# A change to a kernel

A Trainium2 kernel in raw Bass. Each change is traced through the code before it is run; then its result is given, and at the end why.

## The inputs

The reference program's inputs, by name, type and shape:

~~~text
L0_attn_hidden_states: float32 [2, 512, 256]
L0_attn_w_qkv: float32 [768, 256]
L0_attn_w_o: float32 [256, 256]
L0_ffn_wq: float32 [256, 2048]
L0_ffn_bq: float32 [2048]
L0_ffn_wk: float32 [256, 2048]
L0_ffn_bk: float32 [2048]
L0_ffn_wv: float32 [256, 2048]
L0_ffn_bv: float32 [2048]
L0_ffn_wo: float32 [2048, 256]
L0_ffn_bo: float32 [256]
L0_ffn_ln1_w: float32 [256]
L0_ffn_ln1_b: float32 [256]
L0_ffn_ln2_w: float32 [256]
L0_ffn_ln2_b: float32 [256]
L0_ffn_w_gate: float32 [256, 4]
L0_ffn_we1: float32 [4, 256, 256]
L0_ffn_be1: float32 [4, 256]
L0_ffn_we2: float32 [4, 256, 256]
L0_ffn_be2: float32 [4, 256]
L1_attn_norm_w: float32 [256]
L1_attn_in_proj_w: float32 [1024, 256]
L1_attn_conv_w: float32 [512, 1, 4]
L1_attn_conv_b: float32 [512]
L1_attn_x_proj_w: float32 [33, 512]
L1_attn_dt_w: float32 [512, 1]
L1_attn_dt_b: float32 [512]
L1_attn_A_log: float32 [512, 16]
L1_attn_D_param: float32 [512]
L1_attn_out_proj_w: float32 [256, 512]
L1_ffn_Wr: float32 [256, 8]
L1_ffn_Wg: float32 [8, 256, 256]
L1_ffn_Wu: float32 [8, 256, 256]
L1_ffn_Wd: float32 [8, 256, 256]
~~~

## The kernel

This version passes the check below. Parts that the changes do not touch are left out, as marked.

~~~python
from contextlib import ExitStack
import concourse.bass as bass
from concourse import mybir
ALU = mybir.AluOpType
ACT = mybir.ActivationFunctionType
AX = mybir.AxisListType
F32 = mybir.dt.float32
F32R = mybir.dt.float32r
BF16 = mybir.dt.bfloat16
U32 = mybir.dt.uint32
ds = bass.ds
P = 128
D = 256
KD = D // P
T = 1024
NT = T // P
B = 2
S = T // B
QT = S // P
EPS = 1e-5
A_H, A_HD = 16, 16
A_G = 4
A_GROUPS = A_H // A_G
A_STEPS = B * A_G * QT
B_H, B_HD = 16, 128
# ... lines 26 to 29 left out
DI = 512
KI = DI // P
NS = 16
TAPS = 4
class Order:
    def __init__(self, eng, sem, base=0):
        self.eng, self.sem, self.base, self.n = eng, sem, base, 0
    def mark(self, ins):
        ins.then_inc(self.sem, 1)
        self.n += 1
    def sync(self, behind=0):
        self.eng.wait_ge(self.sem, self.base + (self.n - behind))
def build_program(nc, a, out):
    top = ExitStack()
    with top:
        def sb(name, shape, dt=F32, ctx=top):
            return ctx.enter_context(nc.sbuf_tensor(name, shape, dt))
        sems = {}
        def sem(name):
            if name not in sems:
                sems[name] = top.enter_context(nc.semaphore(name))
            return sems[name]
        psum = top.enter_context(nc.psum_tensor("psum", [P, 8, 512], F32))
        bank = [psum[:, i, :] for i in range(8)]
        ident = sb("ident", [P, P])
# ... lines 55 to 58 left out
        res = sb("res", [P, NT, D])
        pre = sb("pre", [P, NT, D])
        nrm = sb("nrm", [P, NT, D])
        xT = sb("xT", [P, KD, T])
        xh, xl = sb("xh", [P, KD, T], F32R), sb("xl", [P, KD, T], F32R)
# ... lines 64 to 71 left out
        rmsw = sb("rmsw", [P, KD])
# ... lines 73 to 88 left out
        def norm_stats(v, own, t, src):
            own.mark(v.bn_stats(stats[:, t, :], src[:, t, :]))
            own.sync()
            own.mark(v.bn_aggr(mv[:, t, :], stats[:, t, :]))
        def norm_apply(v, own, k, src, dst, ready=None):
# ... lines 94 to 106 left out
        def transpose_tokens(pe, src, src_ready, done, kt_n=KD, base=0):
# ... lines 108 to 114 left out
        def evac_transposed(eng, which, done, ready, scale=None, bias=None):
            for half in range(2):
                eng.wait_ge(done, half * KD + which + 1)
                src = bank[half * KD + which][:, :]
                dst = xT[:, which, half * S:(half + 1) * S]
                w = scale[:, which:which + 1] if scale is not None else 1.0
                b = bias[:, which:which + 1] if bias is not None else 0.0
                if which == 0:
                    ins = eng.activation(dst, src, ACT.Identity, bias=b, scale=w)
                elif scale is None:
                    ins = eng.tensor_copy(dst, src)
                else:
                    ins = eng.tensor_scalar(dst, src, w, b, ALU.mult, ALU.add)
                ins.then_inc(ready, 1)
        lay = ExitStack()
        with lay:
# ... lines 131 to 144 left out
            HALF = A_STEPS // B
# ... lines 146 to 149 left out
            with nc.Block() as blk:
# ... lines 151 to 156 left out
                                         a["xT"][kt * P:(kt + 1) * P, half * S:(half + 1) * S]).then_inc(sem(f"a_x{half}"), 16)
# ... lines 158 to 169 left out
                def _(pe):
# ... lines 171 to 214 left out
                    def weigh(g, e):
                        b, i = e // QT, e % QT
                        wait_taken(g, A_G * e + A_G - 2)
                        wait_taken(g, A_G * e + A_G - 1)
# ... lines 219 to 225 stand in the diff
                                                val[b][:, j, 32 * h:32 * h + 32],
# ... lines 227 to 276 left out
                    with pe.Fori(0, A_GROUPS - 1) as g:
# ... lines 278 to 287 stand in the diff
                            ins = pe.matmul(bank[t % 4][:, 0:D], attT[:, g, t * P:(t + 1) * P], wo[:, g, :],
                                            start=(g == 0), stop=(g == A_GROUPS - 1))
# ... lines 290 to 293 left out
                def _(act):
# ... lines 295 to 298 left out
                    def group(g, last):
                        for s in range(A_STEPS + 2):
                            if s < A_STEPS:
# ... lines 302 to 305 left out
                                act.activation(pr[s % 3][:, 0:w], sc[s % 3][:, 0:w], ACT.Exp, bias=nmax[:, s:s + 1],
                                               scale=1.0, accum_out=ssum[:, s:s + 1]).then_inc(sem("a_exp"), 1)
                            if s == A_STEPS and not last:
                                take(qT[0][:, :], g * 5 + 5, q_scale)
                            if s >= 2 and on_act(s - 2):
                                w = (step(s - 2)[1] + 1) * P
                                act.wait_ge(sem("a_turned"), g * A_STEPS + (s - 1))
                                act.activation(prT[(s - 2) % (2 * A_G)][:, 0:w], tp[s % 2][:, 0:w],
                                               ACT.Copy).then_inc(sem("a_prT_act"), 1)
                            if s == HALF + 4:
                                take(rT[:, :], g * 5 + 4)
                            if s == A_STEPS and not last:
# ... lines 318 to 324 stand in the diff
                    take(qT[1][:, :], 3, q_scale)
                    with act.Fori(0, A_GROUPS - 1) as g:
# ... lines 327 to 329 left out
                    evac_transposed(act, 0, sem("a_turn2"), sem("a_xT"), ln1w, ln1b)
                @blk.vector
                def _(v):
# ... lines 333 to 342 left out
                    def widen(g, b):
                        cols = slice(b * HALF, (b + 1) * HALF)
# ... lines 345 to 353 left out
                                        rT[:, :], ALU.mult).then_inc(sem("a_out"), 1)
                    def group(g, last):
# ... lines 356 to 373 left out
                        if not last:
                            take_keys(1, g * 3 + 5)
# ... lines 376 to 381 stand in the diff
                    take(val[1][:, :, :].rearrange("p t d -> p (t d)"), 3)
                    with v.Fori(0, A_GROUPS - 1) as g:
# ... lines 384 to 406 left out
        lay = ExitStack()
        with lay:
# ... lines 409 to 426 left out
            with nc.Block() as blk:
# ... lines 428 to 445 left out
                def _(pe):
# ... lines 447 to 476 left out
                    def turn(h, s):
# ... lines 478 to 480 left out
                        for j in range(s % QT + 1):
                            ins = pe.transpose(tp[s % 2][:, j * P:(j + 1) * P], pr[s % 3][:, j * P:(j + 1) * P],
                                               ident[:, :])
                        ins.then_inc(sem("b_turned"), 1)
# ... lines 485 to 491 stand in the diff
                        ins.then_inc(sem("b_weighed"), 1)
                    def head(h, last):
# ... lines 494 to 511 left out
                    with pe.Fori(0, B_H - 1) as h:
# ... lines 513 to 519 stand in the diff
                        for h in range(B_H):
                            ins = pe.matmul(bank[t % 4][:, 0:D], attT[:, h, t * P:(t + 1) * P], wo[:, h, :],
# ... lines 522 to 526 left out
                def _(act):
# ... lines 528 to 531 left out
                                       ACT.Identity, bias=bv[:, ds(h, 1)]).then_inc(sem("b_out"), 1)
                    def head(h, last):
# ... lines 534 to 537 left out
                        for s in range(B_STEPS + 2):
                            if s < B_STEPS:
# ... lines 540 to 543 left out
                                act.activation(pr[s % 3][:, 0:w], sc[s % 3][:, 0:w], ACT.Exp, bias=nmax[:, s:s + 1],
                                               scale=1.0, accum_out=ssum[:, s:s + 1]).then_inc(sem("b_exp"), 1)
                            if s >= 2:
                                b, i = (s - 2) // QT, (s - 2) % QT
                                act.wait_ge(sem("b_turned"), h * B_STEPS + (s - 1))
                                act.activation(prT[b][:, 0:i + 1, i * P:(i + 1) * P],
                                               tp[s % 2][:, 0:(i + 1) * P].rearrange("p (j q) -> p j q", q=P),
                                               ACT.Copy).then_inc(sem("b_prT"), 1)
# ... lines 552 to 557 stand in the diff
                    evac_transposed(act, 0, sem("b_turn2"), sem("b_xT"), ln2w, ln2b)
                @blk.vector
                def _(v):
                    own = Order(v, sem("v_own_b"))
                    half = P // 2
# ... lines 563 to 623 left out
        def mixture(tag, experts, gated, init, k_norm):
# ... lines 625 to 628 left out
            with lay:
# ... lines 630 to 637 left out
                acc = sb(name + "acc", [P, NT, D], ctx=lay)
# ... lines 639 to 647 left out
                with nc.Block() as blk:
                    @blk.sync
                    def _(sp):
                        sp.dma_start(wr[:, :, :], a[name + "wr"].rearrange("(k p) e -> p k e", p=P)).then_inc(sem(name + "wr"), 16)
# ... lines 652 to 657 stand in the diff
                                sp.wait_ge(sem(name + "w_lo"), i * 4 + (k - 3))
# ... lines 659 to 683 left out
                                    pe.wait_ge(sem(name + "acc"), t - 3)
                                pe.matmul(down[t % 4][:, 0:D], combT[:, t * P:(t + 1) * P], b2[:, :],
                                          start=True, stop=True).then_inc(sem(name + "bias"), 1)
# ... lines 687 to 713 left out
                                    pe.wait_ge(sem(name + "acc"), i * (2 * NT) + (NT * (k + 1) + t - 3))
# ... lines 715 to 725 left out
                    def _(act):
# ... lines 727 to 743 left out
                        def pair(i, first=False, last=False):
                            for k in range(2):
# ... lines 746 to 755 left out
                                else:
                                    for mt in range(KF):
# ... lines 758 to 760 left out
                                        act.activation(hid[mt][:, :],
                                                       psum[:, 2 * mt:2 * mt + 2, :].rearrange("p b s -> p (b s)"), ACT.Gelu,
                                                       bias=b1[:, mt, ds(i * 2 + k, 1)]).then_inc(sem(name + "hid"), 1)
# ... lines 764 to 778 left out
                        pair(0, first=True, last=(pairs == 1))
                        if pairs > 2:
# ... lines 781 to 786 stand in the diff
                        pe8 = probs8[:, :, 0:experts]
                        def wide(x, n=experts):
# ... lines 789 to 849 left out
                        def split(i, n, src):
# ... lines 851 to 855 left out
                            v.tensor_tensor(hid_l[k][:, mt, c * S:(c + 1) * S], src, hi.bitcast(F32),
                                            ALU.subtract).then_inc(sem(name + "hid_lo"), 1)
                        route_shift()
                        for c in range(B):
                            half = slice(c * S, (c + 1) * S)
# ... lines 861 to 867 stand in the diff
                                    split(i, n, hid[n % 2][:, 0:S])
                                    if first and n == 0:
                                        route_softmax()
                                    if first and n == 1:
                                        route_top()
                                    if first and n == 2:
                                        route_weights()
                                    if first and n == 3:
                                        init(v, own, acc, down, sem(name + "bias"), sem(name + "acc"))
                            else:
                                if first:
                                    route_softmax()
                                    route_top()
                                for n in range(8):
                                    split(i, n, hid[n // 2 % 2][:, n % 2 * S:(n % 2 + 1) * S])
                                    if first and n == 5:
                                        route_weights()
                                if first:
                                    init(v, own, acc, down, sem(name + "bias"), sem(name + "acc"))
                            for k in range(2):
                                for t in range(NT):
                                    v.wait_ge(sem(name + "down"), i * (2 * NT) + (NT * k + t + 1))
                                    v.wait_ge(sem(name + "acc"), i * (2 * NT) + (NT * k + t + 1))
# ... lines 891 to 902 stand in the diff
                        def split_up(i, k):
                            pool.wait_ge(sem(name + "w_hi"), i * 4 + (1 + k))
                            pool.tensor_tensor(wup_l[k][:, :, :, :], up_in[k][:, 0:n_up, :, :],
                                               wup_h[k][:, :, :, :].bitcast(F32),
                                               ALU.subtract).then_inc(sem(name + "w_lo"), 1)
# ... lines 908 to 912 left out
                        def pair(i, last=False):
                            for k in range(2):
                                split_down(i, k)
                            if not last:
                                for k in range(2):
                                    split_up(i + 1, k)
# ... lines 919 to 924 left out
                        if k_norm == 7:
                            dst = out.rearrange("b s d -> (b s) d").rearrange("(t p) d -> p t d", p=P)
                            for half in range(2):
                                pool.wait_ge(sem(name + "normed"), 4 * (half + 1))
                                pool.dma_start(dst[:, 4 * half:4 * half + 4, :],
                                               res[:, 4 * half:4 * half + 4, :]).then_inc(sem("stored"), 16)
                            pool.wait_ge(sem("stored"), 32)
        def init_b(v, own, acc, down, bias, ready):
            for t in range(NT):
                own.mark(v.tensor_tensor(acc[:, t, :], res[:, t, :], pre[:, t, :], ALU.add))
            for t in range(NT):
# ... lines 936 to 953 stand in the diff
            dt = xin
            du = sb("c_du", [P, KI, T], ctx=lay)
            conv = [sb(f"c_conv{i}", [P, B, S], ctx=lay) for i in range(2)]
            bc_f = sb("c_bc_f", [2 * NS, T], ctx=lay)
# ... lines 958 to 1009 stand in the diff
                                  start=True, stop=True).then_inc(sem("c_bb"), 1)
                        pe.matmul(cb[u][:, :], sel[:, ds(n + NS, 1), :].rearrange("p a m -> p (a m)"), cols_b,
                                  start=True, stop=True).then_inc(sem("c_cb"), 1)
                    def total(b, n, stop=False):
                        for m in range(KI):
                            pe.wait_ge(sem("c_hc"), n * KI + (b * NS * KI + KI + m + 1))
                            pe.matmul(yacc[m][:, :], ident[:, :], hc[m][:, :], start=False,
                                      stop=stop).then_inc(sem("c_sum"), 1)
                    def two(b, j, last):
                        for u in range(2):
                            total(b, j * 2 + u, last and u == 1)
# ... lines 1021 to 1030 stand in the diff
                        spread(b, 0, 0)
# ... lines 1032 to 1034 left out
                                      stop=False).then_inc(sem("c_sum"), 1)
# ... lines 1036 to 1042 stand in the diff
                            pe.wait_ge(sem("c_pre"), t - 3)
# ... lines 1044 to 1047 left out
                    pe.wait_ge(sem("c_pre"), NT)
# ... lines 1049 to 1079 stand in the diff
                    def two(b, j, last):
                        for u in range(2):
                            for m in range(KI):
                                act.wait_ge(sem("c_scan"), j * (2 * KI) + (b * NS * KI + KI * u + m + 1))
                                act.wait_ge(sem("c_nega"), 1)
# ... lines 1085 to 1096 stand in the diff
                        two(b, NS // 2 - 1, True)
                    evac_transposed(act, 0, sem("c_turn2"), sem("c_xT2"))
# ... lines 1099 to 1119 stand in the diff
                        own.mark(v.tensor_scalar(conv[m % 2][:, :, :], xin[:, m, :, 0:S], cw[:, m, 0:1], cols[:, CB, m:m + 1],
                                                 ALU.mult, ALU.add))
                        for k in range(1, TAPS):
                            own.sync()
                            ins = v.scalar_tensor_tensor(out=conv[m % 2][:, :, :], in0=xin[:, m, :, k:k + S],
                                                         scalar=cw[:, m, k:k + 1], in1=conv[m % 2][:, :, :],
                                                         op0=ALU.mult, op1=ALU.add)
                            if k < TAPS - 1:
# ... lines 1128 to 1174 stand in the diff
                    def times_c(b, n, m, u):
                        done = b * NS * KI + m + 1
                        v.wait_ge(sem("c_scan"), n * KI + (KI + done))
                        if m == 0:
                            v.wait_ge(sem("c_cb"), n + (b * NS + 1))
                        v.wait_ge(sem("c_sum"), n * KI + (b * (NS + 1) * KI + m + 1))
                        v.tensor_tensor(hc[m][:, :], st[m][:, :], cb[u][:, :], ALU.mult).then_inc(sem("c_hc"), 1)
# ... lines 1182 to 1189 left out
                    for b in range(B):
                        with v.Fori(0, NS // 2) as j:
# ... lines 1192 to 1197 stand in the diff
                        v.wait_ge(sem("c_oproj"), t + 1)
                        v.scalar_tensor_tensor(out=pre[:, t, :], in0=res[:, t, :], scalar=2.0,
                                               in1=bank[t % 4][:, 0:D], op0=ALU.mult,
                                               op1=ALU.add).then_inc(sem("c_pre"), 1)
                        v.wait_ge(sem("c_pre"), t + 1)
                        norm_stats(v, own, t, pre)
                    norm_apply(v, own, 6, pre, res, sem("c_res"))
# ... lines 1205 to 1219 stand in the diff
                    pool_rstd(pool, 6)
        def init_d(v, own, acc, down, bias, ready):
            for t in range(NT):
                v.tensor_copy(acc[:, t, :], res[:, t, :]).then_inc(ready, 1)
        mixture("d", MOE_D, True, init_d, 7)
def kernel(**inputs):
# ... lines 1226 to 1235 left out
    def put(name, v):
        arrays["in_" + name] = np.ascontiguousarray(v)
# ... lines 1238 to 1246 left out
    sel = np.zeros((P, 2 * NS, P), f32)
# ... lines 1248 to 1277 left out
    put("m_b1", x["L0_ffn_be1"].reshape(MOE_B, KF, P).transpose(2, 1, 0))
# ... lines 1279 to 1286 stand in the diff
                            by_part(x["L1_attn_dt_b"]), by_part(x["L1_attn_D_param"])], 1))
# ... lines 1288 to 1298 left out
~~~

## The check

Each version is built for the chip and then run in the instruction-level simulator with its race detector on. The run must end, and the outputs must be finite and agree with the reference within bounds. A version can fail by a data race, a semaphore race, a deadlock, NaN or inf, wrong values, a read of memory that it has not written, or a refusal by the build. The simulator fills memory that was never written with NaN and refuses most reads of bytes that still belong to an earlier tile.

## Change 1, to the kernel above

~~~diff
--- before.py
+++ after.py
@@ -219,7 +219,7 @@
                         if i == 0:
                             pe.wait_ge(sem("a_x0_out"), g * 5 + 2)
                             pe.wait_ge(sem("a_x1_out"), g * 3 + 3)
-                            pe.wait_ge(sem("a_out"), g * 2 + b)
+                            pe.wait_ge(sem("a_out"), g * 2 + (b + 1))
                         for j in range(i + 1):
                             for h in range(A_G):
                                 ins = pe.matmul(ob[32 * h:32 * h + 32, i * P:(i + 1) * P],
@@ -278,10 +278,10 @@
                         group(g, False)
                     group(A_GROUPS - 1, True)
                     pe.wait_ge(sem("a_wo"), 16)
-                    pe.wait_ge(sem("a_out"), 2 * A_GROUPS - 1)
+                    pe.wait_ge(sem("a_out"), 2 * A_GROUPS)
                     for t in range(NT):
                         if t == QT:
-                            pe.wait_ge(sem("a_out"), 2 * A_GROUPS)
+                            pe.wait_ge(sem("a_out"), 2 * A_GROUPS + 1)
                         if t >= 4:
                             pe.wait_ge(sem("a_pre"), t - 3)
                         for g in range(A_GROUPS):
@@ -318,7 +318,7 @@
                                 take(val[0][:, :, :].rearrange("p t d -> p (t d)"), g * 5 + 6)
                         if not last:
                             take(qT[1][:, :], g * 5 + 7, q_scale)
-                        act.wait_ge(sem("a_out"), g * 2 + 1)
+                        act.wait_ge(sem("a_out"), g * 2 + 2)
                         take(rT[:, :], g * 5 + (5 if last else 8))
                     take(qT[0][:, :], 1, q_scale)
                     take(val[0][:, :, :].rearrange("p t d -> p (t d)"), 2)
@@ -376,6 +376,7 @@
                             take(val[1][:, :, :].rearrange("p t d -> p (t d)"), g * 3 + 6)
                         results(g, 1, g * 5 + (5 if last else 8))
                     v.memset(power[:, :], -0.5).then_inc(sem("power"), 1)
+                    v.sem_inc(sem("a_out"), 1)
                     v.wait_ge(sem("a_zeroed"), 2)
                     take_keys(0, 1)
                     take_keys(1, 2)
@@ -485,7 +486,7 @@
                     def weigh(h, b):
                         pe.wait_ge(sem("b_prT"), h * B_STEPS + QT * (b + 1))
                         pe.wait_ge(sem("b_val"), h * 2 + (b + 1))
-                        pe.wait_ge(sem("b_out"), h * 2 + b)
+                        pe.wait_ge(sem("b_out"), h * 2 + (b + 1))
                         for j in range(QT):
                             ins = pe.matmul(ob[:, j * P:S], val[:, b * QT + j, :], prT[b][:, j, j * P:S],
                                             start=(j == 0), stop=(j == QT - 1))
@@ -513,7 +514,7 @@
                         head(h, False)
                     head(B_H - 1, True)
                     pe.wait_ge(sem("b_wo"), 16)
-                    pe.wait_ge(sem("b_out"), 2 * B_H)
+                    pe.wait_ge(sem("b_out"), 2 * B_H + 1)
                     for t in range(NT):
                         if t >= 4:
                             pe.wait_ge(sem("b_h"), t - 3)
@@ -552,6 +553,7 @@
                             if s == QT + 3:
                                 out_head(h, 0)
                         out_head(h, 1)
+                    act.sem_inc(sem("b_out"), 1)
                     with act.Fori(0, B_H - 1) as h:
                         head(h, False)
                     head(B_H - 1, True)
@@ -652,6 +654,8 @@
                         if not gated:
                             sp.dma_start(b1[:, :, :], a[name + "b1"]).then_inc(sem(name + "b1"), 16)
                             sp.dma_start(b2[:, :], a[name + "b2"]).then_inc(sem(name + "b2"), 16)
+                        if tag == "m":
+                            load_state_space(sp)
                         with sp.Fori(1, pairs) as i:
                             for k in range(2):
                                 src = a[name + "wup"][ds(i * 2 + k, 1), :, :, :, :].rearrange("a p c k n -> p (a c k) n")
@@ -781,6 +785,11 @@
                             with act.Fori(1, pairs - 1) as i:
                                 pair(i)
                         pair(pairs - 1, last=True)
+                        if tag == "m":
+                            for t in range(NT):
+                                act.wait_ge(sem(name + "normed"), t + 1)
+                                act.activation(pre[:, t, :], res[:, t, :], ACT.Square,
+                                               accum_out=ssq[:, t:t + 1]).then_inc(sem("c_ssq"), 1)
                     @blk.vector
                     def _(v):
                         own = Order(v, sem("v_own_" + tag))
@@ -861,7 +870,7 @@
                             v.wait_ge(sem("x_hi_" + tag), c + 1)
                             v.tensor_tensor(xl[:, :, half], xT[:, :, half], xh[:, :, half].bitcast(F32),
                                             ALU.subtract).then_inc(sem("x_lo_" + tag), 1)
-                        def pair(i, first=False):
+                        def pair(i, first=False, last=False):
                             if gated:
                                 for n in range(8):
                                     product(i, n)
@@ -891,12 +900,14 @@
                                     v.scalar_tensor_tensor(out=acc[:, t, :], in0=down[t % 4][:, 0:D],
                                                            scalar=comb[:, t, ds(i * 2 + k, 1)], in1=acc[:, t, :],
                                                            op0=ALU.mult, op1=ALU.add).then_inc(sem(name + "acc"), 1)
+                                    if last and k == 1:
+                                        v.wait_ge(sem(name + "acc"), i * (2 * NT) + (NT * k + t + 2))
+                                        norm_stats(v, own, t, acc)
                         pair(0, True)
-                        with v.Fori(1, pairs) as i:
-                            pair(i)
-                        v.wait_ge(sem(name + "acc"), NT * (experts + 1))
-                        for t in range(NT):
-                            norm_stats(v, own, t, acc)
+                        if pairs > 2:
+                            with v.Fori(1, pairs - 1) as i:
+                                pair(i)
+                        pair(pairs - 1, last=True)
                         norm_apply(v, own, k_norm, acc, res, sem(name + "normed"))
                     @blk.gpsimd
                     def _(pool):
@@ -936,18 +947,29 @@
                 own.sync()
                 v.wait_ge(bias, t + 1)
                 v.tensor_tensor(acc[:, t, :], down[t % 4][:, 0:D], acc[:, t, :], ALU.add).then_inc(ready, 1)
+        ssq = sb("ssq", [P, NT])
+        ahead = top.enter_context(ExitStack())
+        win = sb("c_win", [P, KD, 2 * DI], ctx=ahead)
+        wx = sb("c_wx", [P, KI, 2 * NS + 1], ctx=ahead)
+        wout = sb("c_wout", [P, KI, D], ctx=ahead)
+        cw = sb("c_cw", [P, KI, TAPS], ctx=ahead)
+        cols = sb("c_cols", [P, 4, KI], ctx=ahead)
+        alog = sb("c_alog", [P, KI, NS], ctx=ahead)
+        sel = sb("c_sel", [P, 2 * NS, P], BF16, ctx=ahead)
+        sel_step = sb("c_sel_step", [P, P], ctx=ahead)
+        def load_state_space(sp):
+            sp.dma_start(win[:, :, :], a["c_win"].rearrange("(k p) n -> p k n", p=P)).then_inc(sem("c_loaded"), 16)
+            sp.dma_start(cw[:, :, :], a["c_cw"]).then_inc(sem("c_loaded"), 16)
+            sp.dma_start(cols[:, :, :], a["c_cols"]).then_inc(sem("c_loaded"), 16)
+            sp.dma_start(alog[:, :, :], a["c_alog"]).then_inc(sem("c_loaded"), 16)
+            sp.dma_start(wx[:, :, :], a["c_wx"].rearrange("(k p) n -> p k n", p=P)).then_inc(sem("c_loaded"), 16)
+            sp.dma_start(sel_step[:, :], a["c_sel_step"]).then_inc(sem("c_loaded"), 16)
+            sp.dma_start(sel[:, :, :], a["c_sel"]).then_inc(sem("c_loaded"), 16)
+            sp.dma_start(wout[:, :, :], a["c_wout"].rearrange("(k p) n -> p k n", p=P)).then_inc(sem("c_loaded"), 16)
         mixture("m", MOE_B, False, init_b, 4)
         lay = ExitStack()
         with lay:
-            win = sb("c_win", [P, KD, 2 * DI], ctx=lay)
-            wx = sb("c_wx", [P, KI, 2 * NS], ctx=lay)
-            wdt = sb("c_wdt", [P, KI, P], ctx=lay)
-            wout = sb("c_wout", [P, KI, D], ctx=lay)
-            cw = sb("c_cw", [P, KI, TAPS], ctx=lay)
-            cols = sb("c_cols", [P, 4, KI], ctx=lay)
-            alog = sb("c_alog", [P, KI, NS], ctx=lay)
             nega = sb("c_nega", [P, KI, NS], ctx=lay)
-            sel = sb("c_sel", [P, 2 * NS, P], BF16, ctx=lay)
             xin = sb("c_xin", [P, KI, B, S + TAPS - 1], ctx=lay)
             gz = sb("c_gz", [P, KI, T], ctx=lay)
             xc = sb("c_xc", [P, KI, T], ctx=lay)
@@ -958,52 +980,84 @@
             bc_p = sb("c_bc_p", [2 * NS, T], BF16, ctx=lay)
             bcs = sb("c_bcs", [P, T], BF16, ctx=lay)
             dg = sb("c_dg", [P, KI, P], ctx=lay)
+            dtap = sb("c_dtap", [P, TAPS, P], ctx=lay)
             bs = [sb(f"c_bs{u}", [P, S], ctx=lay) for u in range(2)]
             da = [sb(f"c_da{m}", [P, S], ctx=lay) for m in range(KI)]
             dbu = [sb(f"c_dbu{m}", [P, S], ctx=lay) for m in range(KI)]
+            with ExitStack() as early:
+                win_h = sb("c_win_h", [P, KD, 2 * DI], F32R, ctx=early)
+                win_l = sb("c_win_l", [P, KD, 2 * DI], F32R, ctx=early)
             st = [sb(f"c_st{m}", [P, S], ctx=lay) for m in range(KI)]
             hc = [sb(f"c_hc{m}", [P, S], ctx=lay) for m in range(KI)]
-            ssq = sb("c_ssq", [P, NT], ctx=lay)
             yacc, bb, cb = bank[0:4], bank[4:6], bank[6:8]
+            bconv, bproj, bstep = bank[0:2], bank[2:4], bank[4:6]
+            bz = [bank[i] for i in (6, 7, 0, 1)]
+            row = 2 * NS
+            CH = [(b, m) for b in range(B) for m in range(KI)]
+            def halved(b):
+                return slice(b * S, (b + 1) * S)
+            def split_rows(eng, own, b):
+                rest = bc_f[:, halved(b)]
+                part = bc_p[:, halved(b)]
+                own.mark(eng.tensor_copy(bcs[0:32, halved(b)], bs[b][0:32, :]))
+                own.sync()
+                own.mark(eng.tensor_tensor(rest, bs[b][0:32, :], bcs[0:32, halved(b)], ALU.subtract))
+                own.sync()
+                own.mark(eng.tensor_copy(part, rest))
+                own.sync()
+                own.mark(eng.tensor_tensor(rest, rest, part, ALU.subtract))
+                own.mark(eng.tensor_copy(bcs[32:64, halved(b)], part))
+                own.sync()
+                eng.tensor_copy(bcs[64:96, halved(b)], rest).then_inc(sem("c_split"), 1)
             CB, DTW, DTB, DP = range(4)
             def by_b(x):
                 return x.rearrange("p (b s) -> p b s", b=B)
             with nc.Block() as blk:
                 @blk.sync
                 def _(sp):
-                    sp.dma_start(win[:, :, :], a["c_win"].rearrange("(k p) n -> p k n", p=P)).then_inc(sem("c_win"), 16)
-                    sp.dma_start(cw[:, :, :], a["c_cw"]).then_inc(sem("c_small"), 16)
-                    sp.dma_start(cols[:, :, :], a["c_cols"]).then_inc(sem("c_small"), 16)
-                    sp.dma_start(alog[:, :, :], a["c_alog"]).then_inc(sem("c_small"), 16)
-                    sp.dma_start(wx[:, :, :], a["c_wx"].rearrange("(k p) n -> p k n", p=P)).then_inc(sem("c_wx"), 16)
-                    sp.dma_start(wdt[:, :, :], a["c_wdt"].rearrange("(k p) n -> p k n", p=P)).then_inc(sem("c_wx"), 16)
-                    sp.dma_start(sel[:, :, :], a["c_sel"]).then_inc(sem("c_sel"), 16)
-                    sp.dma_start(wout[:, :, :], a["c_wout"].rearrange("(k p) n -> p k n", p=P)).then_inc(sem("c_wout"), 16)
                     load_first("d", sp, True)
                 @blk.tensor
                 def _(pe):
                     transpose_tokens(pe, nrm, sem("c_nrm"), sem("c_turn"), base=0)
-                    pe.wait_ge(sem("c_win"), 16)
-                    pe.wait_ge(sem("c_xT"), 4)
-                    for n in range(16):
+                    def in_proj(n, dst):
                         m, b = n // 2, n % 2
+                        for kt in range(KD):
+                            wh, wl = (w[:, kt, m * P:(m + 1) * P] for w in (win_h, win_l))
+                            x_h, x_l = (x[:, kt, b * S:(b + 1) * S] for x in (xh, xl))
+                            pe.matmul(dst[:, :], wh, x_h, start=(kt == 0), stop=False)
+                            pe.matmul(dst[:, :], wl, x_h, start=False, stop=False)
+                            ins = pe.matmul(dst[:, :], wh, x_l, start=False, stop=(kt == KD - 1))
+                        ins.then_inc(sem("c_in"), 1)
+                    pe.wait_ge(sem("c_win_lo"), 1)
+                    for n in range(8):
+                        if n < 2:
+                            pe.wait_ge(sem("c_x_lo"), 2 * n + 2)
                         if n >= 4:
                             pe.wait_ge(sem("c_in_out"), n - 3)
-                        for kt in range(KD):
-                            ins = pe.matmul(bank[4 + n % 4][:, :], win[:, kt, m * P:(m + 1) * P],
-                                            xT[:, kt, b * S:(b + 1) * S], start=(kt == 0), stop=(kt == KD - 1))
-                        ins.then_inc(sem("c_in"), 1)
-                    pe.wait_ge(sem("c_wx"), 32)
-                    pe.wait_ge(sem("c_xc"), KI)
+                        in_proj(n, bank[4 + n % 4])
+                    pe.wait_ge(sem("c_dtap"), TAPS)
+                    pe.wait_ge(sem("c_zero"), 2)
+                    for b in range(B):
+                        pe.wait_ge(sem("c_in_out"), 7 + b)
+                        for k in range(TAPS):
+                            ins = pe.matmul(bconv[b][:, :], dtap[:, k, :], xin[:, KI - 1, b, k:k + S],
+                                            start=(k == 0), stop=(k == TAPS - 1))
+                        ins.then_inc(sem("c_conv_pe"), 1)
+                    pe.wait_ge(sem("c_loaded"), 128)
+                    pe.wait_ge(sem("c_xc"), KI + 1)
                     for b in range(B):
                         for kt in range(KI):
-                            ins = pe.matmul(bank[b][0:2 * NS, :], wx[:, kt, :], xc[:, kt, b * S:(b + 1) * S],
+                            ins = pe.matmul(bproj[b][0:row + 1, :], wx[:, kt, :], xc[:, kt, b * S:(b + 1) * S],
                                             start=(kt == 0), stop=(kt == KI - 1))
                         ins.then_inc(sem("c_bc"), 1)
-                        for kt in range(KI):
-                            ins = pe.matmul(bank[2 + b][:, :], wdt[:, kt, :], xc[:, kt, b * S:(b + 1) * S],
-                                            start=(kt == 0), stop=(kt == KI - 1))
-                        ins.then_inc(sem("c_step"), 1)
+                    for b in range(B):
+                        pe.wait_ge(sem("c_rows"), b + 1)
+                        pe.matmul(bstep[b][:, :], sel_step[:, :], bs[b][:, :], start=True,
+                                  stop=True).then_inc(sem("c_step"), 1)
+                    for n in range(8):
+                        if n >= 4:
+                            pe.wait_ge(sem("c_z"), n - 3)
+                        in_proj(8 + n, bz[n % 4])
                     def spread(b, n, u):
                         cols_b = bcs[:, b * S:(b + 1) * S]
                         pe.matmul(bb[u][:, :], sel[:, ds(n, 1), :].rearrange("p a m -> p (a m)"), cols_b,
@@ -1021,10 +1075,11 @@
                             if not last:
                                 pe.wait_ge(sem("c_bs"), j * 2 + (b * NS + u + 1))
                                 spread(b, j * 2 + (u + 2), u)
-                    pe.wait_ge(sem("c_split"), 1)
-                    pe.wait_ge(sem("c_sel"), 16)
+                    pe.wait_ge(sem("c_split"), 2)
+                    pe.wait_ge(sem("c_loaded"), 128)
                     pe.wait_ge(sem("c_hc"), KI)
                     pe.wait_ge(sem("c_v"), 2 * KI)
+                    pe.wait_ge(sem("c_z"), 8)
                     for b in range(B):
                         if b:
                             pe.wait_ge(sem("c_y"), KI)
@@ -1036,7 +1091,7 @@
                         with pe.Fori(0, NS // 2 - 1) as j:
                             two(b, j, False)
                         two(b, NS // 2 - 1, True)
-                    pe.wait_ge(sem("c_wout"), 16)
+                    pe.wait_ge(sem("c_loaded"), 128)
                     pe.wait_ge(sem("c_y"), 2 * KI)
                     for t in range(NT):
                         if t >= 4:
@@ -1049,31 +1104,50 @@
                     transpose_tokens(pe, res, sem("c_res"), sem("c_turn2"))
                 @blk.scalar
                 def _(act):
-                    for t in range(NT):
-                        act.activation(pre[:, t, :], res[:, t, :], ACT.Square,
-                                       accum_out=ssq[:, t:t + 1]).then_inc(sem("c_ssq"), 1)
-                    evac_transposed(act, 0, sem("c_turn"), sem("c_xT"), rmsw, None)
-                    for n in range(16):
-                        m, b = n // 2, n % 2
+                    act.wait_ge(sem("c_loaded"), 128)
+                    act.activation(win_h[:, :, :], win[:, :, :], ACT.Copy).then_inc(sem("c_win_hi"), 1)
+                    for half in range(2):
+                        act.wait_ge(sem("c_turn"), half * KD + 1)
+                        cols_x = slice(half * S, (half + 1) * S)
+                        act.activation(xT[:, 0, cols_x], bank[half * KD][:, :], ACT.Identity,
+                                       scale=rmsw[:, 0:1]).then_inc(sem("c_x0"), 1)
+                        act.wait_ge(sem("c_x0"), half + 1)
+                        act.activation(xh[:, 0, cols_x], xT[:, 0, cols_x], ACT.Copy).then_inc(sem("c_x0_hi"), 1)
+                    for n in range(8):
                         act.wait_ge(sem("c_in"), n + 1)
-                        if m < KI:
-                            act.activation(xin[:, m, b, TAPS - 1:], bank[4 + n % 4][:, :],
-                                           ACT.Copy).then_inc(sem("c_in_out"), 1)
-                        else:
-                            act.activation(gz[:, m - KI, b * S:(b + 1) * S], bank[4 + n % 4][:, :],
-                                           ACT.Silu).then_inc(sem("c_in_out"), 1)
-                    for m in range(KI):
+                        act.activation(xin[:, n // 2, n % 2, TAPS - 1:], bank[4 + n % 4][:, :],
+                                       ACT.Copy).then_inc(sem("c_in_out"), 1)
+                    def silu_conv(m):
                         act.wait_ge(sem("c_conv"), m + 1)
                         act.activation(xc[:, m, :], conv[m % 2][:, :, :].rearrange("p b s -> p (b s)"),
                                        ACT.Silu).then_inc(sem("c_xc"), 1)
-                    act.wait_ge(sem("c_small"), 48)
+                    silu_conv(0)
+                    silu_conv(1)
+                    act.wait_ge(sem("c_loaded"), 128)
+                    for b in range(B):
+                        act.wait_ge(sem("c_conv_pe"), b + 1)
+                        act.activation(xc[:, KI - 1, b * S:(b + 1) * S], bconv[b][:, :], ACT.Silu,
+                                       bias=cols[:, CB, KI - 1:KI]).then_inc(sem("c_xc"), 1)
+                    silu_conv(2)
+                    for b in range(B):
+                        act.wait_ge(sem("c_bc"), b + 1)
+                        act.wait_ge(sem("c_zero"), 5)
+                        act.activation(bs[b][0:row + 1, :], bproj[b][0:row + 1, :], ACT.Copy).then_inc(sem("c_rows"), 1)
                     act.activation(nega[:, :, :], alog[:, :, :], ACT.Exp).then_inc(sem("c_ea"), 1)
+                    for n, (b, m) in enumerate(CH):
+                        act.wait_ge(sem("c_v"), n + 1)
+                        act.activation(du[:, m, b * S:(b + 1) * S], dt[:, m, b, 0:S], ACT.Abs).then_inc(sem("c_abs"), 1)
+                    for n, (b, m) in enumerate(CH):
+                        x = du[:, m, b * S:(b + 1) * S]
+                        act.wait_ge(sem("c_abs"), n + 1)
+                        act.activation(x, x, ACT.Exp, scale=-1.0).then_inc(sem("c_e"), 1)
+                    for n, (b, m) in enumerate(CH):
+                        x = du[:, m, b * S:(b + 1) * S]
+                        act.wait_ge(sem("c_e"), n + 1)
+                        act.activation(x, x, ACT.Ln, bias=1.0).then_inc(sem("c_l"), 1)
                     for m in range(KI):
-                        act.wait_ge(sem("c_nabs"), m + 1)
-                        act.activation(du[:, m, :], du[:, m, :], ACT.Exp).then_inc(sem("c_e"), 1)
-                    for m in range(KI):
-                        act.wait_ge(sem("c_e"), m + 1)
-                        act.activation(du[:, m, :], du[:, m, :], ACT.Ln, bias=1.0).then_inc(sem("c_l"), 1)
+                        act.wait_ge(sem("c_z"), 2 * m + 2)
+                        act.activation(gz[:, m, :], gz[:, m, :], ACT.Silu).then_inc(sem("c_gz"), 1)
                     def copy_b(b, n, u):
                         act.wait_ge(sem("c_bb"), n + (b * NS + 1))
                         act.activation(bs[u][:, :], bb[u][:, :], ACT.Copy).then_inc(sem("c_bs"), 1)
@@ -1085,12 +1159,13 @@
                                 act.activation(da[m][:, :], dt[:, m, b, 0:S], ACT.Exp,
                                                scale=nega[:, m, ds(j * 2 + u, 1)]).then_inc(sem("c_da"), 1)
                             if not (last and u == 1):
-                                act.wait_ge(sem("c_dbu"), j * (2 * KI) + (b * NS * KI + KI * u))
+                                act.wait_ge(sem("c_dbu"), j * (2 * KI) + (b * NS * KI + KI * (u + 1)))
                                 copy_b(b, j * 2 + (u + 1), (u + 1) % 2)
-                    act.wait_ge(sem("c_dt"), KI)
+                    act.wait_ge(sem("c_split"), 2)
                     for b in range(B):
+                        act.wait_ge(sem("c_dt"), (b + 1) * KI)
                         if b:
-                            act.wait_ge(sem("c_dbu"), NS * KI)
+                            act.wait_ge(sem("c_dbu"), NS * KI + KI)
                         copy_b(b, 0, 0)
                         with act.Fori(0, NS // 2 - 1) as j:
                             two(b, j, False)
@@ -1099,21 +1174,35 @@
                 @blk.vector
                 def _(v):
                     own = Order(v, sem("v_own_c"))
-                    own.mark(v.memset(xin[:, :, :, 0:TAPS - 1], 0.0))
-                    own.mark(v.memset(bcs[:, :].bitcast(F32), 0.0))
                     v.wait_ge(sem("c_ssq"), NT)
                     v.tensor_scalar(var_eps[:, :], ssq[:, :], 1.0 / D, EPS, ALU.mult,
                                     ALU.add).then_inc(sem("var_ready"), 1)
+                    v.wait_ge(sem("c_loaded"), 128)
+                    for k in range(TAPS):
+                        v.tensor_scalar(dtap[:, k, :], ident[:, :], cw[:, KI - 1, k:k + 1], None,
+                                        ALU.mult).then_inc(sem("c_dtap"), 1)
+                    for m in range(KI):
+                        v.tensor_scalar(dg[:, m, :], ident[:, :], cols[:, DP, m:m + 1], None,
+                                        ALU.mult).then_inc(sem("c_hc"), 1)
                     v.wait_ge(sem("rstd_ready"), 5)
                     for t in range(NT):
                         v.tensor_scalar(nrm[:, t, :], res[:, t, :], rstd[:, t:t + 1], None,
                                         ALU.mult).then_inc(sem("c_nrm"), 1)
                     for half in range(2):
+                        cols_x = slice(half * S, (half + 1) * S)
                         v.wait_ge(sem("c_turn"), half * KD + 2)
-                        v.tensor_scalar(xT[:, 1, half * S:(half + 1) * S], bank[half * KD + 1][:, :],
-                                        rmsw[:, 1:2], None, ALU.mult).then_inc(sem("c_xT"), 1)
-                    v.wait_ge(sem("c_small"), 48)
-                    for m in range(KI):
+                        own.mark(v.tensor_scalar(xT[:, 1, cols_x], bank[half * KD + 1][:, :],
+                                                 rmsw[:, 1:2], None, ALU.mult))
+                        own.sync()
+                        own.mark(v.tensor_copy(xh[:, 1, cols_x], xT[:, 1, cols_x]))
+                        own.sync()
+                        for kt in (1, 0):
+                            if kt == 0:
+                                v.wait_ge(sem("c_x0_hi"), half + 1)
+                            v.tensor_tensor(xl[:, kt, cols_x], xT[:, kt, cols_x], xh[:, kt, cols_x].bitcast(F32),
+                                            ALU.subtract).then_inc(sem("c_x_lo"), 1)
+                    v.wait_ge(sem("c_zero"), 2)
+                    for m in range(KI - 1):
                         v.wait_ge(sem("c_in_out"), 2 * m + 2)
                         if m >= 2:
                             v.wait_ge(sem("c_xc"), m - 1)
@@ -1128,47 +1217,36 @@
                                 own.mark(ins)
                             else:
                                 ins.then_inc(sem("c_conv"), 1)
-                    for m in range(KI):
-                        v.tensor_scalar(dg[:, m, :], ident[:, :], cols[:, DP, m:m + 1], None,
-                                        ALU.mult).then_inc(sem("c_hc"), 1)
+                    v.wait_ge(sem("c_zero"), 5)
+                    v.wait_ge(sem("c_rows"), 1)
+                    split_rows(v, own, 0)
+                    for n, (b, m) in enumerate(CH):
+                        v.wait_ge(sem("c_step"), b + 1)
+                        v.tensor_scalar(dt[:, m, b, 0:S], bstep[b][:, :], cols[:, DTW, m:m + 1],
+                                        cols[:, DTB, m:m + 1], ALU.mult, ALU.add).then_inc(sem("c_v"), 1)
+                    for n in range(8):
+                        v.wait_ge(sem("c_in"), 8 + n + 1)
+                        v.tensor_copy(gz[:, n // 2, n % 2 * S:(n % 2 + 1) * S], bz[n % 4][:, :]).then_inc(sem("c_z"), 1)
                     v.wait_ge(sem("c_ea"), 1)
                     v.tensor_scalar(nega[:, :, :], nega[:, :, :], -1.0, None, ALU.mult).then_inc(sem("c_nega"), 1)
-                    for b in range(B):
-                        half = slice(b * S, (b + 1) * S)
-                        v.wait_ge(sem("c_bc"), b + 1)
-                        own.mark(v.tensor_copy(bcs[0:32, half], bank[b][0:32, :]))
-                        own.sync()
-                        own.mark(v.tensor_tensor(bc_f[:, half], bank[b][0:32, :], bcs[0:32, half], ALU.subtract))
-                        own.sync()
-                        own.mark(v.tensor_copy(bc_p[:, half], bc_f[:, half]))
-                        own.sync()
-                        own.mark(v.tensor_tensor(bc_f[:, half], bc_f[:, half], bc_p[:, half], ALU.subtract))
-                        own.mark(v.tensor_copy(bcs[32:64, half], bc_p[:, half]))
-                        own.sync()
-                        own.mark(v.tensor_copy(bcs[64:96, half], bc_f[:, half]))
-                    own.sync()
-                    v.sem_inc(sem("c_split"), 1)
+                    def softplus(b, m):
+                        v.wait_ge(sem("c_l"), b * KI + m + 1)
+                        return v.scalar_tensor_tensor(out=dt[:, m, b, 0:S], in0=dt[:, m, b, 0:S], scalar=0.0,
+                                                      in1=du[:, m, halved(b)], op0=ALU.max, op1=ALU.add)
+                    def times_u(eng, b, m):
+                        eng.wait_ge(sem("c_dt"), b * KI + m + 1)
+                        return eng.tensor_tensor(du[:, m, halved(b)], dt[:, m, b, 0:S], xc[:, m, halved(b)], ALU.mult)
+                    for m in (0, 1, 2, 3):
+                        softplus(0, m).then_inc(sem("c_dt"), 1)
+                    for m in (0, 1):
+                        times_u(v, 0, m).then_inc(sem("c_du"), 1)
                     for m in range(KI):
-                        for b in range(B):
-                            v.wait_ge(sem("c_step"), b + 1)
-                            v.tensor_scalar(dt[:, m, b, 0:S], bank[2 + b][:, :], cols[:, DTW, m:m + 1],
-                                            cols[:, DTB, m:m + 1], ALU.mult, ALU.add).then_inc(sem("c_v"), 1)
-                    for m in range(KI):
-                        v.wait_ge(sem("c_v"), 2 * (m + 1))
-                        v.scalar_tensor_tensor(out=by_b(du[:, m, :]), in0=dt[:, m, :, 0:S], scalar=-1.0,
-                                               in1=dt[:, m, :, 0:S],
-                                               op0=ALU.mult, op1=ALU.min).then_inc(sem("c_nabs"), 1)
-                    for m in range(KI):
-                        v.wait_ge(sem("c_l"), m + 1)
-                        v.scalar_tensor_tensor(out=dt[:, m, :, 0:S], in0=dt[:, m, :, 0:S], scalar=0.0,
-                                               in1=by_b(du[:, m, :]),
-                                               op0=ALU.max, op1=ALU.add).then_inc(sem("c_dt"), 1)
-                        v.wait_ge(sem("c_dt"), m + 1)
-                        v.tensor_tensor(by_b(du[:, m, :]), dt[:, m, :, 0:S], by_b(xc[:, m, :]), ALU.mult).then_inc(sem("c_scan"), 1)
+                        softplus(1, m).then_inc(sem("c_dt"), 1)
+                        times_u(v, 1, m).then_inc(sem("c_scan"), 1)
                     def scan(b, n, m):
                         done = b * NS * KI + m + 1
                         v.wait_ge(sem("c_da"), n * KI + done)
-                        v.wait_ge(sem("c_dbu"), n * KI + done)
+                        v.wait_ge(sem("c_dbu"), n * KI + (KI + done))
                         v.wait_ge(sem("c_hc"), n * KI + done)
                         v.tensor_tensor_scan(st[m][:, :], da[m][:, :], dbu[m][:, :], 0.0, ALU.mult,
                                              ALU.add).then_inc(sem("c_scan"), 1)
@@ -1192,6 +1270,7 @@
                             two(b, j)
                         for m in range(KI):
                             v.wait_ge(sem("c_sum"), (NS + 1) * KI * (b + 1) - KI + m + 1)
+                            v.wait_ge(sem("c_gz"), m + 1)
                             z = gz[:, m, b * S:(b + 1) * S]
                             v.tensor_tensor(z, yacc[m][:, :], z, ALU.mult).then_inc(sem("c_y"), 1)
                     for t in range(NT):
@@ -1205,15 +1284,34 @@
                     evac_transposed(v, 1, sem("c_turn2"), sem("c_xT2"))
                 @blk.gpsimd
                 def _(pool):
+                    own = Order(pool, sem("pool_own_c"))
+                    for b in range(B):
+                        pool.memset(xin[:, :, b, 0:TAPS - 1], 0.0).then_inc(sem("c_zero"), 1)
                     pool_rstd(pool, 5)
+                    pool.wait_ge(sem("c_win_hi"), 1)
+                    pool.tensor_tensor(win_l[:, :, :], win[:, :, :], win_h[:, :, :].bitcast(F32), ALU.subtract).then_inc(sem("c_win_lo"), 1)
+                    pool.memset(bcs[:, :].bitcast(F32), 0.0).then_inc(sem("c_zero"), 1)
+                    for b in range(B):
+                        ins = pool.memset(bs[b][:, :], 0.0)
+                        ins.then_inc(sem("c_zero"), 1)
                     def inputs(b, n, u):
                         pool.wait_ge(sem("c_bs"), n + (b * NS + 1))
                         for m in range(KI):
                             pool.wait_ge(sem("c_scan"), n * KI + (b * NS * KI + m + 1))
                             pool.tensor_tensor(dbu[m][:, :], du[:, m, b * S:(b + 1) * S], bs[u][:, :],
                                                ALU.mult).then_inc(sem("c_dbu"), 1)
-                    pool.wait_ge(sem("c_scan"), KI)
+                    pool.wait_ge(sem("c_rows"), 2)
+                    split_rows(pool, own, 1)
+                    pool.wait_ge(sem("c_split"), 2)
+                    for m in (2, 3):
+                        pool.wait_ge(sem("c_dt"), m + 1)
+                        own.mark(pool.tensor_tensor(du[:, m, halved(0)], dt[:, m, 0, 0:S], xc[:, m, halved(0)], ALU.mult))
+                    own.sync()
+                    pool.sem_inc(sem("c_dbu"), KI)
+                    pool.wait_ge(sem("c_du"), 2)
                     for b in range(B):
+                        if b:
+                            pool.wait_ge(sem("c_scan"), KI)
                         with pool.Fori(0, NS // 2) as j:
                             for u in range(2):
                                 inputs(b, j * 2 + u, u)
@@ -1279,8 +1377,8 @@
     put("m_b2", x["L0_ffn_be2"])
     put("rmsw", by_part(x["L1_attn_norm_w"]))
     put("c_win", x["L1_attn_in_proj_w"].T)
-    put("c_wx", x["L1_attn_x_proj_w"][0:2 * NS].T)
-    put("c_wdt", np.broadcast_to(x["L1_attn_x_proj_w"][2 * NS][:, None], (DI, P)))
+    put("c_wx", x["L1_attn_x_proj_w"].T)
+    put("c_sel_step", np.repeat((np.arange(P) == 2 * NS).astype(f32)[:, None], P, 1))
     put("c_wout", x["L1_attn_out_proj_w"].T)
     put("c_cw", x["L1_attn_conv_w"].reshape(KI, P, TAPS).transpose(1, 0, 2))
     put("c_cols", np.stack([by_part(x["L1_attn_conv_b"]), by_part(x["L1_attn_dt_w"].reshape(-1)),
~~~

### Trace

1. Hunks in order.
 - Attention A: the `a_out` thresholds on PE and ACT rise by one, and the Vector queue gains `v.sem_inc(sem("a_out"), 1)`.
 - Attention B: the same shift for `b_out`, with `act.sem_inc(sem("b_out"), 1)`.
 - Mixture sync: `load_state_space(sp)` for tag "m". Mixture scalar: Square of `res` into `pre` and `ssq`, incrementing `c_ssq`.
 - Mixture vector: `pair` gets `last`. `norm_stats` moves into the last pair's accumulation loop behind a new wait on `name+"acc"`. The old closing wait goes.
 - Allocation: `ssq`, `win`, `wx`, `wout`, `cw`, `cols`, `alog`, `sel` move ahead of mixture m, with `sel_step` new there; all but `ssq` load under `c_loaded`.
 - State space: `win_h`/`win_l` in a short-lived `early` stack, `dtap`, banks renamed as `bconv`, `bproj`, `bstep`, `bz`.
 - State space engines: split F32R in-projection, one convolution channel block on PE, the step row through `sel_step`, softplus by Abs/Exp/Ln, zeroing on Pool, row splitting on Vector for batch 0 and on Pool for batch 1, `c_dbu` offset by KI.
 - Host: `c_wx` full, `c_sel_step` new.

2. `a_out`: the printed increment is `ALU.mult).then_inc(sem("a_out"), 1)` on Vector, two per group. With the preload, the state after (g, b) is g*2 + b + 2. `weigh(0, 0)` waits for 1, met by the preload. `weigh(0, QT)` waits for 2, the first result. ACT waits g*2 + 2 before the second `take(rT)`, the first result of group g. The PE end waits 8, then 9, where 9 = 2*4 + 1 is the full total. The preload precedes Vector's loops, so it does not depend on PE. The printed waits shift consistently.

3. `b_out`: ACT issues the preload before its head loop. `weigh(h, b)` waits h*2 + b + 1, and the end waits 33 for 32 results plus one. Consistent.

4. Prefetch: eight DMAs each add 16 to `c_loaded`, and every wait on it is for 128, the full total. The Trainium skill's DMA page says intermediate values do not show which bytes landed; no reader uses one. `load_state_space`, `ssq` and the tensors are bound before `mixture("m", ...)` runs. `ahead` has no printed close, so its roughly 22 KB also stays through mixture d. The total cannot be formed from the printed lines.

5. Square on ACT: it waits `normed` t + 1 before reading `res[:, t, :]`. Does it overwrite `pre` too soon? `init_b` reads `pre` into `acc` and then does `own.sync()` before later work, and `normed` comes much later. This closes.

6. The moved `norm_stats`. What does `acc` count? `init_b` and `init_d` each increment `ready` NT = 8 times. Each update `(i, k, t)` increments once, so just after it the count is 8 + i*16 + 8*k + t + 1 = i*16 + 8*k + t + 9.
 - Check against the pre-update wait `i * (2 * NT) + (NT * k + t + 1)`: at i = 0, k = 0, t = 0 it is 1, the init of tile 0. It names the previous round's write of tile t.
 - Check against PE's bank reuse, `i * (2 * NT) + (NT * (k + 1) + t - 3)`: at t = 4, k = 0, i = 0 it is 9, exactly update t = 0. The formula holds.
 - Check against the removed wait `NT * (experts + 1)`: with pairs = experts/2, the last update (i = pairs - 1, k = 1, t = 7) gives 16*pairs + 8, the same number.

7. Does the new wait cover the update just issued? It is `v.wait_ge(sem(name + "acc"), i * (2 * NT) + (NT * k + t + 2))`. For k = 1 it asks for i*16 + 8 + t + 2, while the update that wrote `acc[:, t, :]` brings i*16 + 8 + t + 9.
 - First trip, t = 0: asks i*16 + 10; update brings i*16 + 17.
 - Middle, t = 4: asks i*16 + 14; update brings i*16 + 21.
 - Last, t = 7: asks i*16 + 17; update brings i*16 + 24.
 The threshold is short by seven. At t = 0 it names the k = 0 update of tile 1. At t = 7 it names only the k = 1 update of tile 0. It never names the tile being read.

8. Can something else order that read? `norm_stats` opens with `own.mark(v.bn_stats(stats[:, t, :], src[:, t, :]))`, with src = `acc`, and its `own.sync()` stands after this read. The update increments `acc`, not `own`. So the next Vector instruction reads the bytes the one before it writes, with no wait covering the write. The Trainium skill's VectorE page says the DRAIN does not make a same-engine read after write safe, and reports stale reads. The kernel elsewhere places exact waits here, as in `v.wait_ge(sem("c_pre"), t + 1)` before `norm_stats(v, own, t, pre)`. The access is unordered on every trip: a data race in mixture m.

9. State-space aliasing: `st` and `hc` can take the bytes of `win_h` and `win_l`. Are late weight reads ordered? Vector waits `c_in` up to 16 for the `gz` copies before any scan, and PE's last in-projection brings 16. Closed.

10. PSUM reuse: `bconv` takes banks 0 and 1 after PE has seen `c_x_lo` 4, which follows both evacuations. `bstep` takes banks 4 and 5 after `c_in_out` 8. `bz` reuses banks 0 and 1 after `c_xc` 5, which includes both PE convolution halves. The order holds.

11. Step row: `bs[b]` is zeroed on all partitions by Pool (`c_zero` 5) before ACT copies rows 0 to 32. `sel_step` is one only on partition 32, so it broadcasts the step row and the unused rows contribute zero. `split_rows` uses 32-aligned partition starts and SBUF inputs, legal for Pool.

12. `dt` aliases `xin`. Vector overwrites it after `c_step`, which follows PE's `c_xc` 5, hence all convolution reads. `c_dbu` starts at 4 by `pool.sem_inc`, and the printed scan wait adds KI. With `c_scan` at 4 after the batch-1 products, `inputs(0, 0, 0)` waits m + 1; batch 0's `du` is covered by `c_du` and `own.sync()`. No cycle appears.

13. Weighing: the semaphore shifts and state-space reordering hold where printed, and SBUF space is undetermined. The certain fault is step 7's short wait, first met at the end of mixture m, before the state-space block. Numerical staleness would be a consequence, but the race detector should report the unordered write and read of `acc` first. The forecast is a data race.

Verdict before the run: it fails with a data race (chance of passing: 5 in 100).

### Result

The version failed with a data race.

~~~text
RaceCondition: Single-core race (core 0)
READ(m_acc) without proper synchronization with prior op WRITE(m_acc) which is DVE instruction #1063, but this READ is only synchronized with DVE instructions through #1059.
Prior Instruction I-3531 : DVE TensorScalarPtr wait:S[m_acc]>=25 out=[dt.float32@m_acc_set:[[2048, 128], [1, 256]]] in=[dt.float32@psum_set+2048:[[4096, 128], [1, 256]], dt.float32@comb_set+3:[[64, 128], [1, 1]], dt.float32@m_acc_set:[[2048, 128], [1, 256]]] op0=AluOpType.mult reverse0=False op1=AluOpType.add reverse1=False apply_transpose=False is_tensor_scalar_addr=False is_scalar_tensor_tensor=True is_tensor_tensor_scan=False negate_second_output=False  update:S[m_acc]++1
Current Instruction I-3533 : DVE BNStats wait:S[m_acc]>=26 out=[dt.float32@stats_set:[[48, 128], [1, 6]]] in=[dt.float32@m_acc_set:[[2048, 128], [1, 256]]]  update:S[v_own_m]++1
~~~

## Trying a fix

Step 7 found this fault. The prior write is update t = 0 of the last pair: its own wait of 25 gives i = 1, k = 1, and it brings `m_acc` to 33. BNStats waits for only 26. PE's bank wait of 29 likely accounts for #1059.

~~~diff
--- before.py
+++ after.py
@@ -902,5 +902,5 @@
                                                            op0=ALU.mult, op1=ALU.add).then_inc(sem(name + "acc"), 1)
                                     if last and k == 1:
-                                        v.wait_ge(sem(name + "acc"), i * (2 * NT) + (NT * k + t + 2))
+                                        v.wait_ge(sem(name + "acc"), i * (2 * NT) + (NT * (k + 1) + t + 1))
                                         norm_stats(v, own, t, acc)
                         pair(0, True)
~~~

The new threshold is 33 at t = 0 and 40 at t = 7 of mixture m, the exact counts after the updates being read. Each is met by an instruction already issued on the same queue, so the wait cannot deadlock, and mixture d gets the same formula. The risk left is a second fault in the long state-space block, which the first race hid; the printed waits there appear to close. Chance of passing: 88 in 100.

The patched version passed the check.

The run confirms that the corrected count cures the fault in the simulator; the patched version was not run on a chip. The patch gives up nothing of the change: `norm_stats` stays in the last pair's loop, and the wait asks only for the update it must follow. One line serves both mixtures, so no other place needs mending. The reading of #1059 as PE's bank wait, marked likely, leans on left-out lines that guard it.

## Why change 1 failed

The rule that decides is that a same-engine read after a write on Vector needs a wait or an explicit drain covering that write. The Trainium skill's VectorE page says DRAIN does not make such a read safe, with stale reads measured on trn2. In the kernel before the change, `v.wait_ge(sem(name + "acc"), NT * (experts + 1))` protected the reads. A chip is exposed to stale statistics; this kernel was not run on one.

The trace in hindsight. The forecast was right. Step 7 decided it, with step 6's count behind it, and both hold.

Steps 4 and 13 left SBUF space undetermined. The failing version was built and simulated, and the patched version differs only in this wait, so that doubt is settled for the build. The pass also bears out, for the simulator and for the hunks taken together, the shifted `a_out` and `b_out` counts of steps 2 and 3 and the state-space orders of steps 9 to 12, some of which rested on left-out lines. Mixture d uses the same wait, and the failing run stopped before it could show a race there.

To carry over. When a read is moved from behind a closing wait into the loop that writes its bytes, recount the new threshold from the semaphore's first increment, initialization included. Unless another wait or an explicit drain already covers the write, the threshold must be at least the count brought by the very write being read, and no higher than the count that can be reached while the reader waits.
